# A change to a kernel

A Trainium2 kernel in raw Bass. Each change is traced through the code before it is run; then its result is given, and at the end why.

## The inputs

From the reference program:

~~~python
kernel_name = 'mk_macaron_d1_jaxref_r8_86c20f'
_drawn_inputs = setup_inputs
def setup_inputs(seed: int=0):
    np.random.seed(seed)
    _w = jnp.asarray
    def _L0_attn_setup():
        import jax, jax.numpy as jnp
        import numpy as np
        H = 512
        D = H // 4
        key = jax.random.key(seed)
        k1, k2, k3, k4, k5 = jax.random.split(key, 5)
        x = jax.random.normal(k1, (4, 512, H), dtype=jnp.float32)
        s_in = 1.0 / np.sqrt(H)
        Wqkv = jax.random.normal(k2, (H, 3 * D), dtype=jnp.float32) * s_in
        bqkv = jax.random.normal(k3, (3 * D,), dtype=jnp.float32) * 0.01
        Wo = jax.random.normal(k4, (D, H), dtype=jnp.float32) * (1.0 / np.sqrt(D))
        bo = jax.random.normal(k5, (H,), dtype=jnp.float32) * 0.01
        return {'x': x, 'Wqkv': Wqkv, 'bqkv': bqkv, 'Wo': Wo, 'bo': bo}
    _L0_attn_in = _L0_attn_setup()
    def _L0_ffn_setup():
        import jax, jax.numpy as jnp
        import numpy as np
        DIM = 512
        INTER = 128
        E = 16
        GROUPS = 4
        LIM = 2
        K = 2
        SHARED_INTER = 2 * INTER
        SCALE = 1.0
        key = jax.random.key(seed)
        ks = jax.random.split(key, 16)
        def n(k, shape, s=0.02):
            return jax.random.normal(k, shape, jnp.float32) * s
        return {'x': jax.random.normal(ks[0], (1, 256, DIM), jnp.float32), 'router_w': n(ks[1], (DIM, E)), 'router_b': n(ks[2], (E,)), 'router_bias': n(ks[3], (E,), 1.0), 'ew1': n(ks[4], (E, DIM, INTER)), 'eb1': n(ks[5], (E, INTER)), 'ew2': n(ks[6], (E, DIM, INTER)), 'eb2': n(ks[7], (E, INTER)), 'ew3': n(ks[8], (E, INTER, DIM)), 'eb3': n(ks[9], (E, DIM)), 'sw1': n(ks[10], (DIM, SHARED_INTER)), 'sb1': n(ks[11], (SHARED_INTER,)), 'sw2': n(ks[12], (DIM, SHARED_INTER)), 'sb2': n(ks[13], (SHARED_INTER,)), 'sw3': n(ks[14], (SHARED_INTER, DIM)), 'sb3': n(ks[15], (DIM,))}
    _L0_ffn_in = _L0_ffn_setup()
    _d = {'L0_attn_x': _L0_attn_in['x'], 'L0_attn_Wqkv': _L0_attn_in['Wqkv'], 'L0_attn_bqkv': _L0_attn_in['bqkv'], 'L0_attn_Wo': _L0_attn_in['Wo'], 'L0_attn_bo': _L0_attn_in['bo'], 'L0_ffn_router_w': _L0_ffn_in['router_w'], 'L0_ffn_router_b': _L0_ffn_in['router_b'], 'L0_ffn_router_bias': _L0_ffn_in['router_bias'], 'L0_ffn_ew1': _L0_ffn_in['ew1'], 'L0_ffn_eb1': _L0_ffn_in['eb1'], 'L0_ffn_ew2': _L0_ffn_in['ew2'], 'L0_ffn_eb2': _L0_ffn_in['eb2'], 'L0_ffn_ew3': _L0_ffn_in['ew3'], 'L0_ffn_eb3': _L0_ffn_in['eb3'], 'L0_ffn_sw1': _L0_ffn_in['sw1'], 'L0_ffn_sb1': _L0_ffn_in['sb1'], 'L0_ffn_sw2': _L0_ffn_in['sw2'], 'L0_ffn_sb2': _L0_ffn_in['sb2'], 'L0_ffn_sw3': _L0_ffn_in['sw3'], 'L0_ffn_sb3': _L0_ffn_in['sb3']}
    _x0 = _d['L0_attn_x']
    _d['L0_attn_x'] = jax.random.normal(jax.random.fold_in(jax.random.key(seed), 1), (4, 512, 512), dtype=_x0.dtype)
    del _x0
    return _d
def setup_inputs(seed=0):
    import zlib
    import numpy as np
    out = dict(_drawn_inputs(seed))
    spreads = {}
    factors = {'L0_attn_bqkv': 5.206,
     'L0_attn_bo': 5.815,
     'L0_ffn_router_w': 8.0,
     'L0_ffn_router_b': 198.504,
     'L0_ffn_eb1': 8.0,
     'L0_ffn_eb2': 8.0,
     'L0_ffn_sb1': 33.4,
     'L0_ffn_sb2': 32.104}
    for name, (base, spread) in spreads.items():
        noise = np.random.default_rng([zlib.crc32(name.encode()), seed]).standard_normal(out[name].shape)
        drawn = base * np.exp(spread * noise) if base else spread * noise
        out[name] = jnp.asarray(drawn.astype(out[name].dtype))
    for name, factor in factors.items():
        out[name] = (out[name] * factor).astype(out[name].dtype)
    return out
~~~

## The kernel

This version passes the check below. Parts that the changes do not touch are left out, as marked.

~~~python
import concourse.bass as bass
from concourse import mybir
from contextlib import ExitStack
P = 128
D = 512
KC = D // P
T = 2048
NT = T // P
G = 4
GT = NT // G
GW = GT * P
E = 16
EG = 4
TOPK = 2
FI = 128
SI = 256
SF = SI // P
HD = 128
EPS = 1e-5
SCALE = float(HD) ** -0.5
NB = (TOPK * T + E * (P - 1)) // P
NBP = NB + 1
LOW = -3.0e38
OUTSIDE = 1 << 20
C_ID, C_R, C_B = 0, 128, 256
C_REV16 = C_B + NBP
C_REV4 = C_REV16 + 16
C_THR = C_REV4 + 4
C_TK = C_THR + 16
C_P = C_TK + 32
C_EMOD = C_P + 1
C_MASK = C_EMOD + 1
C_SB1 = C_MASK + 3
C_SB2 = C_SB1 + 2
C_BQKV = C_SB2 + 2
C_RB = C_BQKV + 3
C_RBIAS = C_RB + 16
NKEEP = C_RBIAS + 16
S_TRI, S_SELS, S_SELO, S_SELV, S_B12, S_B3 = 0, 128, 256, 384, 512, 768
NONCE = 768 + 512
def macaron_kernel(nc, x_in, keep_in, once_in, rw_in, w12_in, w3_in, sw12_in, sw3_in, wqkv_in, wo_in, out):
    F32, BF16, I32, U32 = mybir.dt.float32, mybir.dt.bfloat16, mybir.dt.int32, mybir.dt.uint32
    ALU, ACT, AX = mybir.AluOpType, mybir.ActivationFunctionType, mybir.AxisListType
    with ExitStack() as ctx:
        def sb(name, shape, dt=F32):
            return ctx.enter_context(nc.sbuf_tensor(name, shape, dt))
        def sem(name):
            return ctx.enter_context(nc.semaphore(name))
        bank = [ctx.enter_context(nc.psum_tensor(f"bank{i}", [P, 512], F32)) for i in range(8)]
# ... lines 50 to 63 left out
        eoh = sb("eoh", [P, NBP], BF16)
        gates = sb("gates", [P, TOPK, NT])
        eid = sb("eid", [1, NBP], I32)
        gidx = sb("gidx", [P, NBP], U32)
# ... lines 68 to 74 left out
        mhalf = sb("mhalf", [P, GT])
        slot_f = sb("slot_f", [P, TOPK * NT])
        slot_i = sb("slot_i", [P, TOPK * NT], I32)
        r_i = sb("r_i", [P, TOPK * NT], I32)
        b_i = sb("b_i", [P, TOPK * NT], I32)
        r_f = sb("r_f", [P, TOPK * NT])
        b_f = sb("b_f", [P, TOPK * NT])
        nmax = sb("nmax", [P, GT])
        rsum = sb("rsum", [P, GT])
        rinv = sb("rinv", [P, GT])
        s16 = sb("s16", [P, 16 * 6])
        xn = sb("xn", [P, 2, D])
        xT = sb("xT", [P, 3, KC, GW])
        shared = sb("shared", [P, 4 * 512])
        work = sb("work", [P, 5888])
        sh_h = shared[:, 0:1024].rearrange("p (f n) -> p f n", f=SF)
        sh_u = shared[:, 1024:1536]
        yin = shared[:, :].rearrange("p (s k n) -> p s k n", s=2, k=2)
        wqkv = work[:, 0:1536].rearrange("p (c n) -> p c n", c=KC)
        wo = work[:, 1536:2048]
# ... lines 95 to 109 left out
        xn_d = [nc.dram_tensor(f"xn_d{l}", [T, D], F32) for l in range(2)]
        y_d = [nc.dram_tensor(f"y_d{l}", [TOPK * T, D], F32) for l in range(2)]
        keep_in_s, once_s, rw_s, x_s = sem("keep_loaded"), sem("once_loaded"), sem("rw_loaded"), [sem(f"x_loaded{g}") for g in range(G)]
        sw12_s, sw3_s, w12_s, w3_s = sem("sw12_loaded"), sem("sw3_loaded"), sem("w12_loaded"), sem("w3_loaded")
        attw_s = sem("attn_weights_loaded")
        consts_s = sem("consts_ready")
        mhalf_s = sem("mhalf_ready")
        vstep = sem("vector_step")
        var_s = sem("variance_ready")
        rstd_s = sem("rstd_ready")
        xn_s = sem("xn_ready")
        xn_out = [sem("xn_stored0"), sem("xn_stored1")]
        tr_s = sem("transposed")
        trc_s = sem("transposed_copied")
        logit_s = sem("logits_done")
        gu_s = sem("shared_gate_up_done")
        shact_s = sem("shared_act_done")
        shmul_s = sem("shared_mul_done")
        z_s = sem("shared_out_done")
        zc_s = sem("shared_out_copied")
        zadd_s = sem("shared_added")
        lb_s = sem("router_exp_in")
        ex_s = sem("router_exp_done")
        chosen_s = sem("chosen_ready")
        prefix_s = sem("prefix_done")
        onehot_s = sem("onehots_ready")
        table_s = sem("table_done")
        index_s = sem("indices_ready")
        gi_s, si_s = sem("gather_index"), sem("scatter_index")
        got_s = [sem("gathered0"), sem("gathered1")]
        put_s = [sem("scattered0"), sem("scattered1")]
        gT_s, gTc_s = sem("block_transposed"), sem("block_transposed_copied")
        egu_s, esilu_s, eh_s = sem("block_gate_up"), sem("block_silu"), sem("block_h")
        ehT_s, ehTc_s = sem("block_h_transposed"), sem("block_h_transposed_copied")
        ed_s, yo_s = sem("block_down"), sem("block_out_ready")
        yin_s = [sem("results_loaded0"), sem("results_loaded1")]
        ysc_s = sem("results_scaled")
        ysc2_s = sem("results_summed")
        comb_s = sem("combined")
        qkv_s, qkvc_s = sem("qkv_done"), sem("qkv_copied")
        sc_s, nmax_s, exp_s, prob_s = sem("scores_done"), sem("row_max_ready"), sem("exp_done"), sem("probs_ready")
        pv_s, pvc_s, o_s, att_s = sem("pv_done"), sem("pv_copied"), sem("attn_out_done"), sem("attn_added")
        out_s = sem("out_stored")
        LN_ORDER = [("f0", 0), ("f0", 1), ("f0", 2), ("f0", 3), ("a", 0), ("a", 1), ("f1", 0), ("a", 2), ("f1", 1),
                    ("a", 3), ("f1", 2), ("f1", 3)]
        LN_AT = {key: GT * n for n, key in enumerate(LN_ORDER)}
        TR_ORDER = [("f0", 0), ("f0", 1), ("f0", 2), ("f0", 3), ("a", 0), ("a", 1), ("p", 0), ("f1", 0), ("a", 2), ("p", 1),
                    ("f1", 1), ("a", 3), ("p", 2), ("f1", 2), ("p", 3), ("f1", 3)]
        TR_AT = {key: GT * n for n, key in enumerate(TR_ORDER)}
        def stores_before(kind, g, i):
            n = 0
            for key in LN_ORDER:
                for j in range(GT):
                    if key == (kind, g) and j == i:
                        return n
                    if key[0] != "a" and j % 2 == i % 2:
                        n += 1
        XT_SLOT = {("f0", g): g % 3 for g in range(G)} | {("a", g): 2 for g in range(G)} | {("f1", g): g % 3 for g in range(G)}
        SH = lambda l, g: l * G + g
        block = ctx.enter_context(nc.Block())
        @block.sync
        def _(sp):
            def store_xn(l, g):
                for i in range(GT):
                    j = LN_AT[f"f{l}", g] + i
                    t = g * GT + i
                    sp.wait_ge(xn_s, j + 1)
                    sp.dma_start(xn_d[l][t * P:(t + 1) * P, :], xn[:, i % 2, :]).then_inc(xn_out[i % 2], 16)
            def load_results(l, g):
                yv = y_d[l].rearrange("(k t p) n -> t p k n", k=TOPK, p=P)
                for i in range(GT):
                    n = l * NT + g * GT + i
                    if n % NT == 0:
                        for s in range(2):
                            sp.wait_ge(put_s[s], 16 * (l + 1) * ((NB + 1 - s) // 2))
                        sp.wait_ge(z_s, GT * G * (l + 1))
                        sp.wait_ge(shmul_s, SF * G * (l + 1))
                    if n % NT >= 2:
                        sp.wait_ge(comb_s, n - 1)
                    sp.dma_start(yin[:, i % 2, :, :], yv[g * GT + i]).then_inc(yin_s[i % 2], 16)
            def store_out(g):
                for t in range(g * GT, (g + 1) * GT):
                    sp.wait_ge(comb_s, NT + t + 1)
                    sp.dma_start(out[t * P:(t + 1) * P, :], x[:, t, :]).then_inc(out_s, 16)
            xv = x_in.rearrange("(t p) n -> p t n", p=P)
            sp.dma_start(x[:, 0:GT, :], xv[:, 0:GT, :]).then_inc(x_s[0], 16)
            sp.dma_start(keep[:, :], keep_in).then_inc(keep_in_s, 16)
            sp.dma_start(rw[:, :, :], rw_in).then_inc(rw_s, 16)
            sp.dma_start(sw12[:, :, :], sw12_in).then_inc(sw12_s, 16)
            sp.dma_start(x[:, GT:2 * GT, :], xv[:, GT:2 * GT, :]).then_inc(x_s[1], 16)
            sp.dma_start(work[:, 0:NONCE], once_in).then_inc(once_s, 16)
            sp.dma_start(sw3[:, :, :], sw3_in).then_inc(sw3_s, 16)
            for g in range(2, G):
                sp.dma_start(x[:, g * GT:(g + 1) * GT, :], xv[:, g * GT:(g + 1) * GT, :]).then_inc(x_s[g], 16)
            store_xn(0, 0)
            for g in range(1, G):
                store_xn(0, g)
            sp.wait_ge(index_s, 1)
            sp.dma_start(wqkv, wqkv_in).then_inc(attw_s, 16)
            sp.dma_start(wo, wo_in).then_inc(attw_s, 16)
            load_results(0, 0)
            load_results(0, 1)
            load_results(0, 2)
            store_xn(1, 0)
            load_results(0, 3)
            store_xn(1, 1)
            store_xn(1, 2)
            store_xn(1, 3)
            for g in range(G):
                load_results(1, g)
                if g:
                    store_out(g - 1)
            store_out(G - 1)
            sp.wait_ge(out_s, 16 * NT)
        @block.gpsimd
        def _(pool):
            def rsqrt(n):
                pool.wait_ge(var_s, n + 1)
                pool.tensor_tensor(rstd[:, :], veps[:, :], mhalf[:, :], ALU.pow).then_inc(rstd_s, 1)
            def shared_part(l, g):
                u = SH(l, g)
                for f in range(SF):
                    pool.wait_ge(shact_s, u * 2 * SF + 2 * f + 2)
                    pool.tensor_tensor(sh_h[:, f, :], sh_h[:, f, :], sh_u, ALU.mult).then_inc(shmul_s, 1)
                for i in range(GT):
                    t = g * GT + i
                    pool.wait_ge(zc_s, u * GT + i + 1)
                    pool.tensor_tensor(x[:, t, :], x[:, t, :], sh_z[:, i % 2, :], ALU.add).then_inc(zadd_s, 1)
            def combine(l, g):
                for i in range(GT):
                    t = g * GT + i
                    n = l * NT + t
                    pool.wait_ge(yin_s[i % 2], 16 * (n // 2 + 1))
                    if n % NT == 0:
                        pool.wait_ge(zadd_s, GT * G * (l + 1))
                    for k in range(TOPK):
                        pool.tensor_scalar(yin[:, i % 2, k, :], yin[:, i % 2, k, :], gates[:, k, t:t + 1], None,
                                           ALU.mult).then_inc(ysc_s, 1)
                    pool.wait_ge(ysc_s, TOPK * n + 2)
                    pool.tensor_tensor(yin[:, i % 2, 0, :], yin[:, i % 2, 0, :], yin[:, i % 2, 1, :], ALU.add).then_inc(ysc2_s, 1)
                    pool.wait_ge(ysc2_s, n + 1)
                    pool.tensor_tensor(x[:, t, :], x[:, t, :], yin[:, i % 2, 0, :], ALU.add).then_inc(comb_s, 1)
            last_token, last_result = pool.to_reg(T - 1), pool.to_reg(TOPK * T - 1)
            def gather(l, b, q, s):
                pool.tensor_copy(gi[:, s:s + 1], gidx[:, bass.ds(b, 1)]).then_inc(gi_s, 1)
                pool.drain()
                pool.indirect_dma_start(xg[:, s, :], None, xn_d[l][:, :], bass.IndirectOffsetOnAxis(ap=gi[:, s:s + 1], axis=0),
                                        bounds_check=last_token, oob_is_err=False).then_inc(got_s[s], 16)
            def scatter(l, b, s):
                pool.wait_ge(yo_s, l * NB + b + 1)
                pool.tensor_copy(si[:, s:s + 1], sidx[:, bass.ds(b, 1)]).then_inc(si_s, 1)
                pool.drain()
                pool.indirect_dma_start(y_d[l][:, :], bass.IndirectOffsetOnAxis(ap=si[:, s:s + 1], axis=0), yo[:, s, :], None,
                                        bounds_check=last_result, oob_is_err=False).then_inc(put_s[s], 16)
            def experts(l):
                pool.wait_ge(index_s, l + 1)
                for s in range(2):
                    pool.wait_ge(xn_out[s], 16 * (l + 1) * NT // 2)
                gather(l, 0, 0, 0)
                gather(l, 1, 0, 1)
                with pool.Fori(0, NB - 3, 2) as b:
                    for s in range(2):
                        pool.wait_ge(gT_s, b + (l * NB + s + 1))
                        gather(l, b + (s + 2), 0, s)
                        scatter(l, b + s, s)
                for b in range(NB - 3, NB):
                    s = b % 2
                    if b + 2 < NB:
                        pool.wait_ge(gT_s, l * NB + b + 1)
                        gather(l, b + 2, 0, s)
                    scatter(l, b, s)
            pool.memset(mhalf[:, :], -0.5).then_inc(mhalf_s, 1)
            pool.wait_ge(mhalf_s, 1)
            rsqrt(0)
            rsqrt(1)
            shared_part(0, 0)
            rsqrt(2)
            rsqrt(3)
            for g in range(1, G):
                shared_part(0, g)
            experts(0)
            combine(0, 0)
            rsqrt(4)
            combine(0, 1)
            rsqrt(5)
            rsqrt_n = 6
            for g in range(1, G):
                if g + 1 < G:
                    combine(0, g + 1)
                rsqrt(rsqrt_n)
                rsqrt_n += 1
                if g + 1 < G:
                    rsqrt(rsqrt_n)
                    rsqrt_n += 1
            rsqrt(rsqrt_n)
            for g in range(G):
                shared_part(1, g)
            experts(1)
            for g in range(G):
                combine(1, g)
        @block.scalar
        def _(act):
            def copy_T(kind, g, i):
                key = (kind, g)
                k = TR_AT[key] + i
                act.wait_ge(tr_s, k + 1)
                if kind == "p":
                    dst = pT[:, i % 2, :, :]
                else:
                    dst = xT[:, XT_SLOT[key], :, i * P:(i + 1) * P]
                nc.scalar.activation(dst, bank[k % 2][:, :].rearrange("p (c n) -> p c n", c=KC), ACT.Copy).then_inc(trc_s, 1)
            def shared_part(l, g):
                u = SH(l, g)
                for f in range(SF):
                    act.wait_ge(gu_s, u * 2 * SF + 2 * f + 1)
                    if u:
                        act.wait_ge(z_s, u * GT)
                    nc.scalar.activation(sh_h[:, f, :], bank[3][:, :], ACT.Silu, bias=keep[:, C_SB1 + f:C_SB1 + f + 1]).then_inc(shact_s, 1)
                    act.wait_ge(gu_s, u * 2 * SF + 2 * f + 2)
                    if u or f:
                        act.wait_ge(shmul_s, u * SF + f)
                    nc.scalar.activation(sh_u, bank[4][:, :], ACT.Identity, bias=keep[:, C_SB2 + f:C_SB2 + f + 1]).then_inc(shact_s, 1)
                for i in range(GT):
                    n = u * GT + i
                    act.wait_ge(z_s, n + 1)
                    if n >= 2:
                        act.wait_ge(zadd_s, n - 1)
                    nc.scalar.activation(sh_z[:, i % 2, :], bank[6 + i % 2][:, :], ACT.Copy, scale=0.5).then_inc(zc_s, 1)
            def attn_copies(g, n):
                act.wait_ge(qkv_s, 3 * g + n + 1)
                if n < 2:
                    nc.scalar.activation([qT, kT][n], bank[3 + n][:, :], ACT.Identity, bias=keep[:, C_BQKV + n:C_BQKV + n + 1]).then_inc(qkvc_s, 1)
                else:
                    nc.scalar.activation(v, bank[5][:, :].rearrange("p (t n) -> p t n", t=GT), ACT.Copy).then_inc(qkvc_s, 1)
            def exp(g, i):
                act.wait_ge(nmax_s, g * GT + i + 1)
                nc.scalar.activation(prob[:, i % 2, :], bank[3 + i % 2][:, :], ACT.Exp, bias=nmax[:, i:i + 1], scale=SCALE,
                                     accum_out=rsum[:, i:i + 1]).then_inc(exp_s, 1)
            def copy_pv(g, i):
                n = g * GT + i
                act.wait_ge(pv_s, n + 1)
                nc.scalar.activation(oT[:, i % 2, :], bank[6][:, 0:P], ACT.Copy).then_inc(pvc_s, 1)
            def softmax_part(g):
# ... lines 353 to 361 left out
            def router_exp(l):
                act.wait_ge(lb_s, l + 1)
                nc.scalar.activation(work[:, 0:NT * E], work[:, 0:NT * E], ACT.Exp).then_inc(ex_s, 1)
            def block_act(l, b, s):
                q = l * NB + b
                act.wait_ge(egu_s, q + 1)
                nc.scalar.activation(e_silu[:, s, :], bank[3 + s][:, 0:FI], ACT.Silu).then_inc(esilu_s, 1)
            def block_copy_T(l, b, s):
                act.wait_ge(gT_s, b + (l * NB + 1))
                nc.scalar.activation(xgT[:, s, :, :], bank[s][:, :].rearrange("p (c n) -> p c n", c=KC), ACT.Copy).then_inc(gTc_s, 1)
            def experts(l):
                block_copy_T(l, 0, 0)
                with act.Fori(0, NB - 1, 2) as b:
                    for s in range(2):
                        block_act(l, b + s, s)
                        block_copy_T(l, b + (s + 1), 1 - s)
                block_act(l, NB - 1, 0)
            act.wait_ge(keep_in_s, 16)
            for i in range(GT):
                copy_T("f0", 0, i)
            act.dma_start(w12[:, :, :], w12_in).then_inc(w12_s, 16)
            act.dma_start(w3[:, :], w3_in).then_inc(w3_s, 16)
            act.wait_ge(consts_s, 1)
            shared_part(0, 0)
            for g in range(1, G):
                for i in range(GT):
                    copy_T("f0", g, i)
            router_exp(0)
            for g in range(1, G):
# ... lines 391 to 400 left out
            for g in range(1, G):
                last = g == G - 1
                attn_copies(g, 0)
                if not last:
                    copy_T("f1", g - 1, 0)
                    copy_T("f1", g - 1, 1)
                attn_copies(g, 1)
                if not last:
                    copy_T("f1", g - 1, 2)
                    copy_T("f1", g - 1, 3)
                attn_copies(g, 2)
                for i in range(GT):
                    copy_T(*(("f1", g - 1) if last else ("a", g + 1)), i)
                softmax_part(g)
            shared_part(1, 0)
            for i in range(GT):
                copy_T("f1", 3, i)
            router_exp(1)
            for g in range(1, G):
# ... lines 420 to 422 left out
        def _(pe):
            def fill_T(kind, g, i):
                k = TR_AT[kind, g] + i
                pe.wait_ge(xn_s, LN_AT[kind, g] + i + 1)
                if k >= 2:
                    pe.wait_ge(trc_s, k - 1)
                for c in range(KC):
                    ins = pe.transpose(bank[k % 2][:, c * P:(c + 1) * P], xn[:, i % 2, c * P:(c + 1) * P], ident)
                ins.then_inc(tr_s, 1)
            def router(l, g, i):
                key = (f"f{l}", g)
                t = g * GT + i
                pe.wait_ge(trc_s, TR_AT[key] + i + 1)
                for c in range(KC):
                    ins = pe.matmul(bank[2][:, t * E:(t + 1) * E], xT[:, XT_SLOT[key], c, i * P:(i + 1) * P], rw[:, c, :],
                                    start=(c == 0), stop=(c == KC - 1))
                if i == GT - 1:
                    ins.then_inc(logit_s, 1)
            def ffn_tiles(l, g, tiles, flush=False):
                for i in tiles:
                    fill_T(f"f{l}", g, i)
                    if i:
                        router(l, g, i - 1)
                if flush:
                    router(l, g, GT - 1)
            def shared_part(l, g):
                u = SH(l, g)
                src = xT[:, XT_SLOT[f"f{l}", g], :, :]
                for m in range(2 * SF):
                    if u * 2 * SF + m >= 2:
                        pe.wait_ge(shact_s, u * 2 * SF + m - 1)
                    col = (m // 2) * P + (m % 2) * SI
                    for c in range(KC):
                        ins = pe.matmul(bank[3 + m % 2][:, :], sw12[:, c, col:col + P], src[:, c, :], start=(c == 0), stop=(c == KC - 1))
                    ins.then_inc(gu_s, 1)
                pe.wait_ge(shmul_s, (u + 1) * SF)
                for i in range(GT):
                    n = u * GT + i
                    if n >= 2:
                        pe.wait_ge(zc_s, n - 1)
                    if l and g == 0 and i == 1:
                        pe.wait_ge(att_s, NT)
                    o = bank[6 + i % 2][:, :]
                    pe.matmul(o, sel_sb3[:, :], b3[:, :], start=True, stop=False)
                    for f in range(SF):
                        ins = pe.matmul(o, sh_h[:, f, i * P:(i + 1) * P], sw3[:, f, :], start=False, stop=(f == SF - 1))
                    ins.then_inc(z_s, 1)
            def prefix(l):
                chosen = work[:, 4480:4608].bitcast(BF16)
                pe.wait_ge(chosen_s, l + 1)
                pe.matmul(bank[0][:, 0:NT * E], tri[:, :], chosen, start=True, stop=True)
                pe.matmul(bank[1][:, 0:NT * E], ones[:, :], chosen, start=True, stop=True).then_inc(prefix_s, 1)
            def table(l):
                ohr = work[:, 0:2048].bitcast(BF16)
                obv = work[:, 2048:2048 + 48 * 32].bitcast(BF16)
                pe.wait_ge(onehot_s, l + 1)
                for n in range(TOPK * NT):
                    ins = pe.matmul(bank[0][:, 0:2 * NBP], ohr[:, n * P:(n + 1) * P], obv[:, n * 2 * NBP:(n + 1) * 2 * NBP],
                                    start=(n == 0), stop=(n == TOPK * NT - 1))
                ins.then_inc(table_s, 1)
            def qkv(g, n):
# ... lines 484 to 501 left out
            def scores(g, i):
                if i == 0:
                    pe.wait_ge(qkvc_s, 3 * g + 2)
                if i >= 2:
                    pe.wait_ge(exp_s, g * GT + i - 1)
                pe.matmul(bank[3 + i % 2][:, :], qT[:, i * P:(i + 1) * P], kT, start=True, stop=True).then_inc(sc_s, 1)
            def probs_T(g, i):
                k = TR_AT["p", g] + i
                pe.wait_ge(prob_s, g * GT + i + 1)
                pe.wait_ge(trc_s, k - 1)
                for t in range(GT):
                    ins = pe.transpose(bank[k % 2][:, t * P:(t + 1) * P], prob[:, i % 2, t * P:(t + 1) * P], ident)
                ins.then_inc(tr_s, 1)
# ... lines 515 to 523 left out
            def out_proj(g, i):
                n = g * GT + i
                pe.wait_ge(pvc_s, n + 1)
                if n:
                    pe.wait_ge(att_s, n)
                pe.matmul(bank[7][:, :], sel_bo[:, :], b3[:, :], start=True, stop=False)
                pe.matmul(bank[7][:, :], oT[:, i % 2, :], wo, start=False, stop=True).then_inc(o_s, 1)
# ... lines 531 to 543 left out
            def block_T(l, b, s, q16):
                pe.wait_ge(got_s[s], q16)
                pe.wait_ge(gTc_s, b + (l * NB - 1)) if not (l == 0 and isinstance(b, int) and b < 2) else None
                for c in range(KC):
                    ins = pe.transpose(bank[s][:, c * P:(c + 1) * P], xg[:, s, c * P:(c + 1) * P], ident)
                ins.then_inc(gT_s, 1)
            def block_gate_up(l, b, s):
                e = pe.value_load(eid[0:1, bass.ds(b, 1)], min_val=0, max_val=E - 1)
                pe.wait_ge(gTc_s, b + (l * NB + 1))
                if not (l == 0 and isinstance(b, int) and b < 2):
                    pe.wait_ge(eh_s, b + (l * NB - 1))
                o = bank[3 + s][:, 0:2 * FI]
# ... lines 556 to 559 left out
            def block_h_T(l, b, s):
                pe.wait_ge(eh_s, b + (l * NB + 1))
                if not (l == 0 and isinstance(b, int) and b == 0):
                    pe.wait_ge(ehTc_s, b + l * NB)
                pe.transpose(bank[5][:, 0:P], e_h[:, s, :], ident).then_inc(ehT_s, 1)
            def block_down(l, b, s):
                e = pe.value_load(eid[0:1, bass.ds(b, 1)], min_val=0, max_val=E - 1)
                pe.wait_ge(ehTc_s, b + (l * NB + 1))
                if not (l == 0 and isinstance(b, int) and b < 2):
                    pe.wait_ge(yo_s, b + (l * NB - 1))
                o = bank[6 + s][:, :]
                pe.matmul(o, eoh[:, bass.ds(b, 1)].to_broadcast([P, P]), b3[:, :], start=True, stop=False)
                pe.matmul(o, e_hT[:, s, :], w3[:, bass.ds(e * D, D)], start=False, stop=True).then_inc(ed_s, 1)
            def experts(l):
                pe.wait_ge(index_s, l + 1)
                if l == 0:
                    pe.wait_ge(w12_s, 16)
                    pe.wait_ge(w3_s, 16)
                base = [16 * l * ((NB + 1 - s) // 2) for s in range(2)]
                block_T(l, 0, 0, base[0] + 16)
                block_gate_up(l, 0, 0)
                block_T(l, 1, 1, base[1] + 16)
                block_h_T(l, 0, 0)
                block_gate_up(l, 1, 1)
                block_T(l, 2, 0, base[0] + 32)
                pe.wait_ge(zc_s, NT * (l + 1))
                block_down(l, 0, 0)
                block_h_T(l, 1, 1)
                with pe.Fori(2, NB - 1, 2) as b:
                    block_gate_up(l, b, 0)
                    block_T(l, b + 1, 1, b * 8 + (base[1] + 16))
                    block_down(l, b - 1, 1)
                    block_h_T(l, b, 0)
                    block_gate_up(l, b + 1, 1)
                    block_T(l, b + 2, 0, b * 8 + (base[0] + 32))
                    block_down(l, b, 0)
                    block_h_T(l, b + 1, 1)
                block_gate_up(l, NB - 1, 0)
                block_down(l, NB - 2, 1)
                block_h_T(l, NB - 1, 0)
                block_down(l, NB - 1, 0)
# ... lines 601 to 629 left out
                if not last:
                    ffn_tiles(1, g - 1, (2, 3), True)
                qkv(g, 2)
                if last:
                    ffn_tiles(1, g - 1, range(GT), True)
                else:
                    for i in range(GT):
                        fill_T("a", g + 1, i)
                softmax_part(g)
            shared_part(1, 0)
            ffn_tiles(1, 3, range(GT), True)
            shared_part(1, 1)
            prefix(1)
            shared_part(1, 2)
            table(1)
            shared_part(1, 3)
            experts(1)
        @block.vector
        def _(ve):
            steps = [0]
            def settle(ins):
                steps[0] += 1
                ins.then_inc(vstep, 1)
                ve.wait_ge(vstep, steps[0])
            def kc(c, n):
                return keep[:, c:c + n]
            def norm(kind, g):
                n = LN_AT[kind, g] // GT
                if kind == "f0":
                    ve.wait_ge(x_s[g], 16)
                elif kind == "a":
                    ve.wait_ge(comb_s, (g + 1) * GT)
                for i in range(GT):
                    ins = ve.bn_stats(st6[:, i, :], x[:, g * GT + i, :])
                settle(ins)
                for i in range(GT):
                    ins = ve.bn_aggr(mv[:, i, :], st6[:, i, :])
                settle(ins)
                ve.tensor_scalar(veps[:, :], mv[:, :, 1], EPS, None, ALU.add).then_inc(var_s, 1)
                ve.wait_ge(rstd_s, n + 1)
                for i in range(GT):
                    j = LN_AT[kind, g] + i
                    if j >= 2:
                        before = LN_ORDER[(j - 2) // GT]
                        ve.wait_ge(tr_s, TR_AT[before] + (j - 2) % GT + 1)
                        if stores_before(kind, g, i):
                            ve.wait_ge(xn_out[i % 2], 16 * stores_before(kind, g, i))
                    ve.tensor_scalar(xn[:, i % 2, :], x[:, g * GT + i, :], mv[:, i, 0:1], rstd[:, i:i + 1], ALU.subtract,
                                     ALU.mult).then_inc(xn_s, 1)
            def attn(g):
                def row_max(i):
                    ve.wait_ge(sc_s, g * GT + i + 1)
                    settle(ve.tensor_reduce(rinv[:, i:i + 1], bank[3 + i % 2][:, :], AX.X, ALU.max))
                    ve.tensor_scalar(nmax[:, i:i + 1], rinv[:, i:i + 1], -SCALE, None, ALU.mult).then_inc(nmax_s, 1)
                def scale(i):
                    ve.wait_ge(exp_s, g * GT + i + 1)
                    settle(ve.reciprocal(rinv[:, i:i + 1], rsum[:, i:i + 1]))
                    ve.tensor_scalar(prob[:, i % 2, :], prob[:, i % 2, :], rinv[:, i:i + 1], None, ALU.mult).then_inc(prob_s, 1)
                def add(i):
                    t = g * GT + i
                    ve.wait_ge(o_s, t + 1)
                    ve.tensor_tensor(x[:, t, :], x[:, t, :], bank[7][:, :], ALU.add).then_inc(att_s, 1)
# ... lines 692 to 703 left out
            def first_max(out, vals, tmp, red, rev, shape):
                n = shape[-1]
                settle(ve.tensor_reduce(red, vals, AX.X, ALU.max))
                settle(ve.tensor_tensor(tmp, vals, red.unsqueeze(2).to_broadcast(shape), ALU.is_equal))
                settle(ve.tensor_tensor(tmp, tmp, rev, ALU.mult))
                settle(ve.tensor_reduce(red, tmp, AX.X, ALU.max))
                settle(ve.tensor_tensor(out, tmp, red.unsqueeze(2).to_broadcast(shape), ALU.is_equal))
            NE = NT * E
            A = [work[:, n * NE:(n + 1) * NE] for n in range(8)]
            te = lambda a: a.rearrange("p (t e) -> p t e", e=E)
            S3 = [P, NT, E]
            def route_choose(l):
# ... lines 716 to 725 left out
                settle(ve.reciprocal(red, red))
                settle(ve.tensor_tensor(te(sc), te(lg), red.unsqueeze(2).to_broadcast(S3), ALU.mult))
                settle(ve.tensor_tensor(te(sc), te(sc), kc(C_RBIAS, E).unsqueeze(1).to_broadcast(S3), ALU.add))
                sh4 = [P, NT, EG]
# ... lines 730 to 732 left out
                settle(ve.tensor_copy(gk, g1))
                settle(ve.scalar_tensor_tensor(out=gm, in0=g1, scalar=LOW, in1=gm, op0=ALU.mult, op1=ALU.add))
                first_max(g1, gm, gt_, red, rev4, sh4)
                settle(ve.tensor_tensor(gk, gk, g1, ALU.add))
                settle(ve.tensor_scalar(gk, gk, -1.0, -LOW, ALU.add, ALU.mult))
                s64 = [P, NT * EG, E // EG]
                settle(ve.tensor_tensor(ms.rearrange("p (a b) -> p a b", b=E // EG), sc.rearrange("p (a b) -> p a b", b=E // EG),
                                        gk.rearrange("p t j -> p (t j)").unsqueeze(2).to_broadcast(s64), ALU.add))
                rev16 = kc(C_REV16, E).unsqueeze(1).to_broadcast(S3)
                for k in range(TOPK):
                    first_max(te(oh[k]), te(ms), te(tmp), red, rev16, S3)
                    settle(ve.tensor_tensor(tmp, oh[k], sc, ALU.mult))
                    settle(ve.tensor_reduce(red, te(tmp), AX.X, ALU.add))
                    if k == 0:
                        settle(ve.scalar_tensor_tensor(out=ms, in0=oh[0], scalar=LOW, in1=ms, op0=ALU.mult, op1=ALU.add))
                    settle(ve.tensor_scalar(gates[:, k, :], red, 0.5, None, ALU.mult))
                chosen = work[:, 4480:4608].bitcast(BF16)
                ve.tensor_tensor(chosen, oh[0], oh[1], ALU.add).then_inc(chosen_s, 1)
            def route_slots(l):
                oh = [A[4], A[5]]
                tot = [work[:, 6 * NE + n * 384:6 * NE + (n + 1) * 384].rearrange("p (t e) -> p t e", e=E) for n in range(2)]
                PAD = 8
                cnt, nblk, start, tmp16, end = (s16[:, 16 * n:16 * n + 16] for n in range(1, 6))
                cmp = A[0].rearrange("p (a b) -> p a b", b=16)
                slot = te(A[1])
                ve.wait_ge(prefix_s, l + 1)
                ve.memset(tot[0][:, 0:PAD, :], 0.0)
                ve.memset(tot[1][:, 0:PAD, :], 0.0)
                settle(ve.tensor_copy(tot[0][:, PAD:, :], te(bank[1][:, 0:NE])))
                for n, d in enumerate((1, 2, 4, 8)):
                    a, b = tot[n % 2], tot[1 - n % 2]
                    settle(ve.tensor_tensor(b[:, PAD:, :], a[:, PAD:, :], a[:, PAD - d:PAD + NT - d, :], ALU.add))
                incl = tot[0]
                settle(ve.tensor_copy(cnt, incl[:, PAD + NT - 1, :]))
                sh = [P, E, 16]
                settle(ve.tensor_tensor(cmp, cnt.unsqueeze(2).to_broadcast(sh), kc(C_THR, 16).unsqueeze(1).to_broadcast(sh), ALU.is_gt))
                settle(ve.tensor_reduce(nblk, cmp, AX.X, ALU.add))
                settle(ve.tensor_tensor(cmp, kc(C_THR, 16).unsqueeze(2).to_broadcast(sh), kc(C_THR, 16).unsqueeze(1).to_broadcast(sh), ALU.is_gt))
                settle(ve.tensor_tensor(cmp, cmp, nblk.unsqueeze(1).to_broadcast(sh), ALU.mult))
                settle(ve.tensor_reduce(start, cmp, AX.X, ALU.add))
                settle(ve.tensor_tensor(end, start, nblk, ALU.add))
                settle(ve.tensor_scalar(start, start, float(P), None, ALU.mult))
                settle(ve.tensor_tensor(slot, te(bank[0][:, 0:NE]), incl[:, PAD - 1:PAD + NT - 1, :], ALU.add))
                settle(ve.tensor_tensor(slot, slot, start.unsqueeze(1).to_broadcast(S3), ALU.add))
                for k in range(TOPK):
                    settle(ve.tensor_tensor(te(A[2]), slot, te(oh[k]), ALU.mult))
                    settle(ve.tensor_reduce(slot_f[:, k * NT:(k + 1) * NT], te(A[2]), AX.X, ALU.add))
                settle(ve.tensor_copy(slot_i[:, :], slot_f[:, :]))
                settle(ve.tensor_scalar(r_i[:, :], slot_i[:, :], P - 1, None, ALU.bitwise_and))
                settle(ve.tensor_scalar(b_i[:, :], slot_i[:, :], 7, None, ALU.logical_shift_right))
                settle(ve.tensor_copy(r_f[:, :], r_i[:, :]))
                settle(ve.tensor_copy(b_f[:, :], b_i[:, :]))
                ecmp = work[:, 2048:2048 + NBP * E].rearrange("p (b e) -> p b e", e=E)
                she = [P, NBP, E]
                eb = work[:, 3072:3072 + NBP]
                settle(ve.tensor_tensor(ecmp, kc(C_B, NBP).unsqueeze(2).to_broadcast(she), end.unsqueeze(1).to_broadcast(she), ALU.is_ge))
                settle(ve.tensor_reduce(eb, ecmp, AX.X, ALU.add))
                settle(ve.tensor_scalar(eb, eb, float(E - 1), None, ALU.min))
                settle(ve.tensor_copy(eid[0:1, :], eb[0:1, :]))
                settle(ve.tensor_scalar(eoh[:, :], eb, keep[:, C_EMOD:C_EMOD + 1], None, ALU.is_equal))
                NK = TOPK * NT
                ohr = work[:, 0:2048].bitcast(BF16).rearrange("p (n r) -> p n r", r=P)
                obv = work[:, 2048:2048 + NBP * NK].bitcast(BF16).rearrange("p (n v b) -> p n v b", v=2, b=NBP)
                shb = [P, NK, NBP]
                settle(ve.tensor_tensor(ohr, kc(C_R, P).unsqueeze(1).to_broadcast([P, NK, P]), r_f[:, :].unsqueeze(2).to_broadcast([P, NK, P]), ALU.is_equal))
                ob = work[:, 3584:3584 + NBP * NK // 2].bitcast(BF16).rearrange("p (n b) -> p n b", b=NBP)
                settle(ve.tensor_tensor(ob, kc(C_B, NBP).unsqueeze(1).to_broadcast(shb), b_f[:, :].unsqueeze(2).to_broadcast(shb), ALU.is_equal))
                settle(ve.tensor_tensor(obv[:, :, 0, :], ob, kc(C_TK, NK).unsqueeze(2).to_broadcast(shb), ALU.mult))
                ve.tensor_scalar(obv[:, :, 1, :], ob, keep[:, C_P:C_P + 1], None, ALU.mult).then_inc(onehot_s, 1)
            def route_index(l):
                tk, pos, row, none = (work[:, 64 * n:64 * n + NBP] for n in range(4))
                ri = work[:, 256:256 + NBP].bitcast(I32)
                ni = work[:, 320:320 + NBP].bitcast(I32)
                ve.wait_ge(table_s, l + 1)
                settle(ve.tensor_copy(tk, bank[0][:, 0:NBP]))
                settle(ve.tensor_scalar(none, tk, 0.0, float(OUTSIDE), ALU.is_equal, ALU.mult))
                settle(ve.tensor_scalar(row, tk, -1.0, float(P), ALU.add, ALU.mult))
                settle(ve.tensor_tensor(row, row, bank[0][:, NBP:2 * NBP], ALU.add))
                settle(ve.tensor_scalar(row, row, 0.0, None, ALU.max))
                settle(ve.tensor_tensor(pos, row, none, ALU.add))
                settle(ve.tensor_copy(sidx[:, :], pos))
                settle(ve.tensor_scalar(pos, row, float(T), -float(T), ALU.is_ge, ALU.mult))
                settle(ve.tensor_tensor(row, row, pos, ALU.add))
                settle(ve.tensor_tensor(row, row, none, ALU.add))
                ve.tensor_copy(gidx[:, :], row).then_inc(index_s, 1)
            def block_h(l, b, s):
                ve.wait_ge(esilu_s, b + (l * NB + 1))
                ve.tensor_tensor(e_h[:, s, :], e_silu[:, s, :], bank[3 + s][:, FI:2 * FI], ALU.mult).then_inc(eh_s, 1)
            def block_hT(l, b, s):
                ve.wait_ge(ehT_s, b + (l * NB + 1))
                ve.tensor_copy(e_hT[:, s, :], bank[5][:, 0:P]).then_inc(ehTc_s, 1)
            def block_out(l, b, s, q16=None):
                ve.wait_ge(ed_s, b + (l * NB + 1))
                if q16 is not None:
                    ve.wait_ge(put_s[s], q16)
                ve.tensor_copy(yo[:, s, :], bank[6 + s][:, :]).then_inc(yo_s, 1)
            def experts(l):
                base = [16 * l * ((NB + 1 - s) // 2) for s in range(2)]
                block_h(l, 0, 0)
                block_hT(l, 0, 0)
                block_h(l, 1, 1)
                block_out(l, 0, 0, base[0] or None)
                block_hT(l, 1, 1)
                block_h(l, 2, 0)
                block_out(l, 1, 1, base[1] or None)
                block_hT(l, 2, 0)
                with ve.Fori(3, NB - 1, 2) as b:
                    block_h(l, b, 1)
                    block_out(l, b - 1, 0, b * 8 + (base[0] - 8))
                    block_hT(l, b, 1)
                    block_h(l, b + 1, 0)
                    block_out(l, b, 1, b * 8 + (base[1] - 8))
                    block_hT(l, b + 1, 0)
                block_out(l, NB - 1, 0, base[0] + 8 * (NB - 1))
            norm("f0", 0)
            once = lambda c, n: work[:, c:c + n]
            ve.wait_ge(once_s, 16)
# ... lines 850 to 856 left out
            NR = 2 * FI + D
# ... lines 858 to 863 left out
            settle(ve.tensor_tensor(raw, raw, mid, ALU.subtract))
            m = [keep[:, C_MASK + n:C_MASK + n + 1] for n in range(3)]
            settle(ve.tensor_scalar(acc, hi, m[0], None, ALU.mult))
            settle(ve.scalar_tensor_tensor(out=acc, in0=mid, scalar=m[1], in1=acc, op0=ALU.mult, op1=ALU.add))
            settle(ve.scalar_tensor_tensor(out=acc, in0=raw, scalar=m[2], in1=acc, op0=ALU.mult, op1=ALU.add))
            settle(ve.tensor_copy(b12[:, :], acc[:, 0:2 * FI]))
            ve.tensor_copy(b3[:, :], acc[:, 2 * FI:NR]).then_inc(consts_s, 1)
            for g in range(1, G):
                norm("f0", g)
            route_choose(0)
            route_slots(0)
            route_index(0)
            experts(0)
            norm("a", 0)
            norm("a", 1)
            attn(0)
            for g in range(1, G):
                norm("f1", g - 1)
                if g + 1 < G:
                    norm("a", g + 1)
                attn(g)
            norm("f1", G - 1)
            route_choose(1)
            route_slots(1)
            route_index(1)
            experts(1)
def kernel(**inputs):
    import numpy as np
    import concourse.bacc as bacc
    from concourse.bass_utils import run_bass_kernel_spmd
    a = {k.removeprefix("L0_"): np.asarray(v, dtype=None) for k, v in inputs.items()}
    f32 = np.float32
    keep = np.zeros((P, NKEEP), f32)
    p = np.arange(P)
    keep[:, C_ID:C_ID + P] = np.eye(P, dtype=f32)
    keep[:, C_R:C_R + P] = np.arange(P)
    keep[:, C_B:C_B + NBP] = np.arange(NBP)
    keep[:, C_REV16:C_REV16 + 16] = 16 - np.arange(16)
    keep[:, C_REV4:C_REV4 + 4] = 4 - np.arange(4)
    keep[:, C_THR:C_THR + 16] = P * np.arange(16)
    keep[:, C_TK:C_TK + 32] = 1 + np.arange(32)
    keep[:, C_P] = p
    keep[:, C_EMOD] = np.where(p < 3 * E, p % E, -1)
    part = np.full(P, -1)
    part[:3 * E] = np.arange(3 * E) // E
    part[3 * E:3 * E + 9] = np.arange(9) % 3
    for n in range(3):
        keep[:, C_MASK + n] = part == n
    keep[:, C_SB1:C_SB1 + 2] = a["ffn_sb1"].reshape(SF, P).T
    keep[:, C_SB2:C_SB2 + 2] = a["ffn_sb2"].reshape(SF, P).T
    keep[:, C_BQKV:C_BQKV + 3] = a["attn_bqkv"].reshape(3, HD).T
    keep[:, C_RB:C_RB + E] = a["ffn_router_b"]
    keep[:, C_RBIAS:C_RBIAS + E] = a["ffn_router_bias"]
    once = np.zeros((P, NONCE), f32)
    once[:, S_TRI:S_TRI + P] = p[:, None] < p[None, :]
    once[3 * E:3 * E + 3, S_SELS:S_SELS + P] = 1
    once[3 * E + 3:3 * E + 6, S_SELO:S_SELO + P] = 1
    once[3 * E + 6:3 * E + 9, S_SELV:S_SELV + P] = 1
    for n in range(3):
        once[n * E:(n + 1) * E, S_B12:S_B12 + FI] = a["ffn_eb1"]
        once[n * E:(n + 1) * E, S_B12 + FI:S_B12 + 2 * FI] = a["ffn_eb2"]
        once[n * E:(n + 1) * E, S_B3:S_B3 + D] = a["ffn_eb3"]
    once[3 * E:3 * E + 3, S_B3:S_B3 + D] = a["ffn_sb3"]
    once[3 * E + 3:3 * E + 6, S_B3:S_B3 + D] = a["attn_bo"]
    once[3 * E + 6:3 * E + 9, S_B12:S_B12 + HD] = a["attn_bqkv"][2 * HD:]
    chunks = lambda w: w.reshape(-1, P, w.shape[-1]).transpose(1, 0, 2)
    both = np.stack([a["ffn_ew1"], a["ffn_ew2"]], axis=2)
    arrays = {
        "x_in": a["attn_x"].reshape(T, D),
        "keep_in": keep,
        "once_in": once,
        "rw_in": chunks(a["ffn_router_w"]),
        "w12_in": both.reshape(E, KC, P, 2 * FI).transpose(2, 1, 0, 3).reshape(P, KC, E * 2 * FI),
        "w3_in": a["ffn_ew3"].transpose(1, 0, 2).reshape(P, E * D),
        "sw12_in": chunks(np.concatenate([a["ffn_sw1"], a["ffn_sw2"]], axis=1)),
        "sw3_in": chunks(a["ffn_sw3"]),
        "wqkv_in": chunks(a["attn_Wqkv"]),
        "wo_in": a["attn_Wo"],
    }
    arrays = {k: np.ascontiguousarray(v) for k, v in arrays.items()}
    nc = bacc.Bacc("TRN2", target_bir_lowering=False, num_devices=1)
    ins = [nc.dram_tensor(k, v.shape, mybir.dt.from_np(v.dtype), kind="ExternalInput").ap() for k, v in arrays.items()]
    out = nc.dram_tensor("out", (T, D), mybir.dt.float32, kind="ExternalOutput").ap()
    macaron_kernel(nc, *ins, out)
    r = run_bass_kernel_spmd(nc, [arrays], core_ids=[0])
    return r.results[0]["out"].reshape(G, GW, D)
~~~

## The check

Each version is built for the chip and then run in the instruction-level simulator with its race detector on. The run must end, and the outputs must be finite and agree with the reference within bounds. A version can fail by a data race, a semaphore race, a deadlock, NaN or inf, wrong values, a read of memory that it has not written, or a refusal by the build. The simulator fills memory that was never written with NaN and refuses most reads of bytes that still belong to an earlier tile.

## Change 1, to the kernel above

~~~diff
--- before.py
+++ after.py
@@ -136,6 +136,7 @@
         table_s = sem("table_done")
         index_s = sem("indices_ready")
         gi_s, si_s = sem("gather_index"), sem("scatter_index")
+        started_s = sem("indirect_dmas_started")
         got_s = [sem("gathered0"), sem("gathered1")]
         put_s = [sem("scattered0"), sem("scattered1")]
         gT_s, gTc_s = sem("block_transposed"), sem("block_transposed_copied")
@@ -143,8 +144,6 @@
         ehT_s, ehTc_s = sem("block_h_transposed"), sem("block_h_transposed_copied")
         ed_s, yo_s = sem("block_down"), sem("block_out_ready")
         yin_s = [sem("results_loaded0"), sem("results_loaded1")]
-        ysc_s = sem("results_scaled")
-        ysc2_s = sem("results_summed")
         comb_s = sem("combined")
         qkv_s, qkvc_s = sem("qkv_done"), sem("qkv_copied")
         sc_s, nmax_s, exp_s, prob_s = sem("scores_done"), sem("row_max_ready"), sem("exp_done"), sem("probs_ready")
@@ -169,12 +168,6 @@
         block = ctx.enter_context(nc.Block())
         @block.sync
         def _(sp):
-            def store_xn(l, g):
-                for i in range(GT):
-                    j = LN_AT[f"f{l}", g] + i
-                    t = g * GT + i
-                    sp.wait_ge(xn_s, j + 1)
-                    sp.dma_start(xn_d[l][t * P:(t + 1) * P, :], xn[:, i % 2, :]).then_inc(xn_out[i % 2], 16)
             def load_results(l, g):
                 yv = y_d[l].rearrange("(k t p) n -> t p k n", k=TOPK, p=P)
                 for i in range(GT):
@@ -201,20 +194,13 @@
             sp.dma_start(sw3[:, :, :], sw3_in).then_inc(sw3_s, 16)
             for g in range(2, G):
                 sp.dma_start(x[:, g * GT:(g + 1) * GT, :], xv[:, g * GT:(g + 1) * GT, :]).then_inc(x_s[g], 16)
-            store_xn(0, 0)
-            for g in range(1, G):
-                store_xn(0, g)
             sp.wait_ge(index_s, 1)
             sp.dma_start(wqkv, wqkv_in).then_inc(attw_s, 16)
             sp.dma_start(wo, wo_in).then_inc(attw_s, 16)
             load_results(0, 0)
             load_results(0, 1)
             load_results(0, 2)
-            store_xn(1, 0)
             load_results(0, 3)
-            store_xn(1, 1)
-            store_xn(1, 2)
-            store_xn(1, 3)
             for g in range(G):
                 load_results(1, g)
                 if g:
@@ -235,30 +221,18 @@
                     t = g * GT + i
                     pool.wait_ge(zc_s, u * GT + i + 1)
                     pool.tensor_tensor(x[:, t, :], x[:, t, :], sh_z[:, i % 2, :], ALU.add).then_inc(zadd_s, 1)
-            def combine(l, g):
-                for i in range(GT):
-                    t = g * GT + i
-                    n = l * NT + t
-                    pool.wait_ge(yin_s[i % 2], 16 * (n // 2 + 1))
-                    if n % NT == 0:
-                        pool.wait_ge(zadd_s, GT * G * (l + 1))
-                    for k in range(TOPK):
-                        pool.tensor_scalar(yin[:, i % 2, k, :], yin[:, i % 2, k, :], gates[:, k, t:t + 1], None,
-                                           ALU.mult).then_inc(ysc_s, 1)
-                    pool.wait_ge(ysc_s, TOPK * n + 2)
-                    pool.tensor_tensor(yin[:, i % 2, 0, :], yin[:, i % 2, 0, :], yin[:, i % 2, 1, :], ALU.add).then_inc(ysc2_s, 1)
-                    pool.wait_ge(ysc2_s, n + 1)
-                    pool.tensor_tensor(x[:, t, :], x[:, t, :], yin[:, i % 2, 0, :], ALU.add).then_inc(comb_s, 1)
             last_token, last_result = pool.to_reg(T - 1), pool.to_reg(TOPK * T - 1)
             def gather(l, b, q, s):
                 pool.tensor_copy(gi[:, s:s + 1], gidx[:, bass.ds(b, 1)]).then_inc(gi_s, 1)
-                pool.drain()
+                pool.wait_ge(gi_s, b + (l * NB + 1))
+                pool.sem_inc(started_s)
                 pool.indirect_dma_start(xg[:, s, :], None, xn_d[l][:, :], bass.IndirectOffsetOnAxis(ap=gi[:, s:s + 1], axis=0),
                                         bounds_check=last_token, oob_is_err=False).then_inc(got_s[s], 16)
             def scatter(l, b, s):
                 pool.wait_ge(yo_s, l * NB + b + 1)
                 pool.tensor_copy(si[:, s:s + 1], sidx[:, bass.ds(b, 1)]).then_inc(si_s, 1)
-                pool.drain()
+                pool.wait_ge(si_s, b + (l * NB + 1))
+                pool.sem_inc(started_s)
                 pool.indirect_dma_start(y_d[l][:, :], bass.IndirectOffsetOnAxis(ap=si[:, s:s + 1], axis=0), yo[:, s, :], None,
                                         bounds_check=last_result, oob_is_err=False).then_inc(put_s[s], 16)
             def experts(l):
@@ -288,25 +262,11 @@
             for g in range(1, G):
                 shared_part(0, g)
             experts(0)
-            combine(0, 0)
-            rsqrt(4)
-            combine(0, 1)
-            rsqrt(5)
-            rsqrt_n = 6
-            for g in range(1, G):
-                if g + 1 < G:
-                    combine(0, g + 1)
-                rsqrt(rsqrt_n)
-                rsqrt_n += 1
-                if g + 1 < G:
-                    rsqrt(rsqrt_n)
-                    rsqrt_n += 1
-            rsqrt(rsqrt_n)
+            for n in range(G, len(LN_ORDER)):
+                rsqrt(n)
             for g in range(G):
                 shared_part(1, g)
             experts(1)
-            for g in range(G):
-                combine(1, g)
         @block.scalar
         def _(act):
             def copy_T(kind, g, i):
@@ -317,6 +277,9 @@
                     dst = pT[:, i % 2, :, :]
                 else:
                     dst = xT[:, XT_SLOT[key], :, i * P:(i + 1) * P]
+                if kind in ("f0", "f1"):
+                    t = g * GT + i
+                    act.dma_start(xn_d[int(kind[1])][t * P:(t + 1) * P, :], xn[:, i % 2, :]).then_inc(xn_out[i % 2], 16)
                 nc.scalar.activation(dst, bank[k % 2][:, :].rearrange("p (c n) -> p c n", c=KC), ACT.Copy).then_inc(trc_s, 1)
             def shared_part(l, g):
                 u = SH(l, g)
@@ -653,11 +616,23 @@
                 ve.wait_ge(vstep, steps[0])
             def kc(c, n):
                 return keep[:, c:c + n]
+            def combine(l, g):
+                for i in range(GT):
+                    t = g * GT + i
+                    n = l * NT + t
+                    ve.wait_ge(yin_s[i % 2], 16 * (n // 2 + 1))
+                    if n % NT == 0:
+                        ve.wait_ge(zadd_s, GT * G * (l + 1))
+                    settle(ve.scalar_tensor_tensor(out=x[:, t, :], in0=yin[:, i % 2, 0, :], scalar=gates[:, 0, t:t + 1],
+                                                   in1=x[:, t, :], op0=ALU.mult, op1=ALU.add))
+                    ve.scalar_tensor_tensor(out=x[:, t, :], in0=yin[:, i % 2, 1, :], scalar=gates[:, 1, t:t + 1],
+                                            in1=x[:, t, :], op0=ALU.mult, op1=ALU.add).then_inc(comb_s, 1)
             def norm(kind, g):
                 n = LN_AT[kind, g] // GT
                 if kind == "f0":
                     ve.wait_ge(x_s[g], 16)
                 elif kind == "a":
+                    combine(0, g)
                     ve.wait_ge(comb_s, (g + 1) * GT)
                 for i in range(GT):
                     ins = ve.bn_stats(st6[:, i, :], x[:, g * GT + i, :])
@@ -887,6 +862,8 @@
             route_slots(1)
             route_index(1)
             experts(1)
+            for g in range(G):
+                combine(1, g)
 def kernel(**inputs):
     import numpy as np
     import concourse.bacc as bacc
~~~

### Trace

1. The hunks, in order.
 a. A new semaphore `started_s`; `ysc_s` and `ysc2_s` are dropped.
 b. Sync loses `store_xn` (reads `xn`, writes `xn_d`, waits `xn_s`, increments `xn_out`) and its calls.
 c. Pool loses `combine` (yin, gates, x; `yin_s`, `zadd_s`, `comb_s`).
 d. `gather` and `scatter`: `pool.drain()` becomes a wait on `gi_s` or `si_s`, plus `sem_inc(started_s)`.
 e. Pool's tail becomes `rsqrt` for n = 4..11, then `shared_part(1, g)`, then `experts(1)`.
 f. Scalar's `copy_T` issues the `xn` store for kinds f0 and f1.
 g. Vector gains `combine`, called from `norm("a", g)` and, for l=1, at the end.

2. Semaphore names. `ysc_s` and `ysc2_s` were used only in the removed Pool `combine`; no other printed line uses them. `started_s` is incremented and no printed line waits on it, so it cannot block anything.

3. Removed sync stores. The wait that goes with them is `sp.wait_ge(xn_s, j + 1)`. The replacement on Scalar follows `act.wait_ge(tr_s, k + 1)`. Does that order the DMA after Vector's write of `xn`? `fill_T` waits `xn_s >= LN_AT + i + 1` before the transposes, and the last transpose increments `tr_s`. So the chain is Vector write, `xn_s`, PE transpose, `tr_s`, DMA. For f0 group 0 tile 0: `xn_s` 1, `tr_s` 1. For f1 group 3 tile 3: LN index 47, `xn_s` 48; TR index 63, `tr_s` 64. Slot `i % 2` and rows `t*P` match the old store.

4. Number of stores. f0 groups 0 to 3 are copied in printed lines, 16 tiles. For f1, g=1 and g=2 copy groups 0 and 1, g=3 copies group 2 through `("f1", g - 1) if last`, and group 3 follows `shared_part(1, 0)`. That is 32 stores, 8 per slot per layer. Pool's `16 * (l + 1) * NT // 2` asks 128 and then 256 per slot, which is what arrives.

5. Can two stores in flight fill one `xn_out` wait? The Trainium skill, in "DMA: Bandwidth & Descriptors", warns that two in-flight DMAs sharing a semaphore can satisfy a threshold early. Store order is that of f keys in `TR_ORDER`, the same as in `LN_ORDER`. For tile 2 of f0 group 0, `stores_before` is 1, so Vector waits `xn_out[0] >= 16` before rewriting slot 0; only then do `xn_s`, `tr_s` and the second store follow. For tile 0 of f1 group 0 it is 8, hence 128. For tile 0 of a2 it is 10, hence 160. Each slot has one store in flight at a time; the same wait protects `xn` from overwriting during a store.

6. Deadlock through the move: Vector now waits on stores issued by Scalar at the copy. Tile 4 (f0 group 1 tile 0) needs store 2, issued in Scalar's opening loop. Tile 6 needs store 4, issued only after Scalar's `shared_part(0, 0)`. What does that need? `consts_s`, given before `norm("f0", 1)`; PE's gate/up matmuls and its output matmuls, which raise `z_s`; Pool's products and additions. Pool reaches `shared_part(0, 0)` after `rsqrt(1)`, which needs `var_s >= 2`; Vector gives this before its tile loop. Could PE be stuck at tile 6 first? `fill_T` at k=6 already waits `trc_s >= 5`, the copy of tile 4, next to the store. The store adds no PE requirement that the copy did not already impose.

7. The same in the attention phase. At g=1, `norm("f1", 0)` tile 2 waits for the store of tile 0, which Scalar issues after `attn_copies(1, 0)`. That needs `qkv_s >= 4` from a1's transposes, and Vector finished a1's norm and `attn(0)` earlier. Tiles 0 and 1 of f1 are available without Scalar. For g=3, stores of f1 group 2 follow `attn_copies(3, 2)` and precede `softmax_part(3)`; Vector's `attn(3)` follows that norm, so nothing earlier needs it. For f1 group 3, tile 2 waits for a store after `shared_part(1, 0)`; PE's wait `att_s >= NT` is met by `attn(3)`, ahead of that norm, and Pool's `rsqrt(11)` needs `var_s` 12, given before the tile loop. The bodies of `qkv`, `attn` and `softmax_part` are partly left out; no printed line closes a cycle.

8. Gather counts. NB = (4096 + 2032) // 128 = 47. Gathers 0 and 1 are followed by the loop b = 0, 2, ..., 42, making gathers 2 to 45, and the tail b=44 makes 46: 47 in all. The wait asks `b + l*NB + 1`: 1 for the first, 3 for the loop's first, 47 for the last, 48 for layer 1's first. Each equals the number of increments so far. Scatters do 0..43 in the loop and 44..46 in the tail, 47 likewise.

9. Does dropping the drain expose `gi` or `si`? The increment is attached to `tensor_copy`. The skill page "GPSIMD Engine Reference" says completion comes when all eight cores' writes have landed, and asks for a wait on the producer's completion semaphore where a Pool instruction reads partitions that a different core wrote in the preceding one. The new wait provides that before the index is read.

10. Could the next copy overwrite an index still in use? Gather b+2 waits `gT_s >= b + 1`; that transpose waited on `got_s`, so gather b is finished. For scatter 2, `yo_s >= 3` comes from `block_out(l, 2, 0)`, whose q16 at loop b=3 is 24 + 0 - 8 = 16, so scatter 0 has landed. In layer 1, base is 384 and 368, so the first two blocks wait for all layer-0 scatters. No overwrite remains. Expressions of b plus a constant already serve `yo_s` and `bass.ds`. The Trainium skill does not say whether `sem_inc` has this form.

11. Vector's `combine`. Trip n=0: `yin_s[0] >= 16`, `zadd_s >= 16`; n=15: `yin_s[1] >= 128`; n=16: `yin_s[0] >= 144`, `zadd_s >= 32`; n=31: 256. Sync loads tile n after `comb_s >= n - 1`, so one load per slot is in flight. Each `comb_s` increment is on the second instruction, the last reader of the slot. Between the two instructions on `x[:, t, :]` stands `settle`, and `norm` then waits `comb_s >= (g + 1) * GT` before `bn_stats`. The result is x + y0·g0 + y1·g1, the former sum in another rounding order.

12. Operands. `gates[:, k, t:t + 1]` is [P, 1] fp32, written under `settle` in `route_choose`; both tensors are fp32 SBUF tiles over all partitions, and `out` equals `in1` exactly. The form with a pointer scalar is already used for `m[1]`. `route_choose(1)` rewrites gates later on the same engine, well after the last layer-0 combine.

13. Does the move break sharing of `shared` between yin and sh_h? Layer-0 combine of group 3 precedes a3's norm, whose `xn_s` leads to PE and to Scalar's `copy_T("a", 3)`, ahead of `shared_part(1, 0)`. In layer 1 the loads wait on `put_s`, `z_s >= 32` and `shmul_s >= 16`.

14. Wait cycle over combine: sync's layer-0 loads now run with nothing between them but `comb_s`. `load_results(0, 2)` pauses at n=10 until combine of tile 8, reached in `norm("a", 2)`; nothing else needed sits behind it on sync. Pool's `rsqrt(4)` and later need only `var_s`. At the end, `combine(1, g)` follows `experts(1)`; sync needs all scatters, which Pool issues on `yo_s`, and `store_out` waits 17 to 32 on `comb_s`. No cycle.

15. Weighing: no fault follows from the printed lines. The riskiest new access is the Scalar-issued read of `xn`, ordered by `xn_s` then `tr_s` before it and by `ve.wait_ge(xn_out[i % 2], ...)` after it. The remaining doubt is the builder's form of `sem_inc` and the omitted attention lines. The forecast is that the version passes.

Verdict before the run: it passes the check (chance of passing: 84 in 100).

### Result

The version passed the check.

## Why change 1 passed

A near version deadlocked:

~~~text
DeadlockException: Deadlock detected!
simulate(): machine quiescent with 31 timeline(s) still parked — deadlock:
  core 0 I-119: parked on SemWait { wait: SyncWait { sync_type: semaphore, id: 154, ant_name: Some("combined"), wait_mode: sem_ge_imm, wait_value: Some(9), wait_reg: None }, receive_overhead_ns: 0 }
  core 0 I-1913: parked on SemWait { wait: SyncWait { sync_type: semaphore, id: 117, ant_name: Some("xn_ready"), wait_mode: sem_ge_imm, wait_value: Some(27), wait_reg: None }, receive_overhead_ns: 12 }
[cut]
~~~

From that version to this one:

~~~diff
--- before.py
+++ after.py
@@ -169,10 +169,4 @@
         @block.sync
         def _(sp):
-            def store_xn(l, g):
-                for i in range(GT):
-                    j = LN_AT[f"f{l}", g] + i
-                    t = g * GT + i
-                    sp.wait_ge(xn_s, j + 1)
-                    sp.dma_start(xn_d[l][t * P:(t + 1) * P, :], xn[:, i % 2, :]).then_inc(xn_out[i % 2], 16)
             def load_results(l, g):
                 yv = y_d[l].rearrange("(k t p) n -> t p k n", k=TOPK, p=P)
@@ -201,7 +195,4 @@
             for g in range(2, G):
                 sp.dma_start(x[:, g * GT:(g + 1) * GT, :], xv[:, g * GT:(g + 1) * GT, :]).then_inc(x_s[g], 16)
-            store_xn(0, 0)
-            for g in range(1, G):
-                store_xn(0, g)
             sp.wait_ge(index_s, 1)
             sp.dma_start(wqkv, wqkv_in).then_inc(attw_s, 16)
@@ -210,9 +201,5 @@
             load_results(0, 1)
             load_results(0, 2)
-            store_xn(1, 0)
             load_results(0, 3)
-            store_xn(1, 1)
-            store_xn(1, 2)
-            store_xn(1, 3)
             for g in range(G):
                 load_results(1, g)
@@ -291,4 +278,7 @@
                 else:
                     dst = xT[:, XT_SLOT[key], :, i * P:(i + 1) * P]
+                if kind in ("f0", "f1"):
+                    t = g * GT + i
+                    act.dma_start(xn_d[int(kind[1])][t * P:(t + 1) * P, :], xn[:, i % 2, :]).then_inc(xn_out[i % 2], 16)
                 nc.scalar.activation(dst, bank[k % 2][:, :].rearrange("p (c n) -> p c n", c=KC), ACT.Copy).then_inc(trc_s, 1)
             def shared_part(l, g):
~~~

The place where this could most easily have broken is the store of the f1 tiles, because `combine(0, 2)` now runs on Vector inside `norm("a", 2)`, which comes after `norm("f1", 0)`.

In the near version sync ran `load_results(0, 2)` before `store_xn(1, 0)`. At n = 10 it waits `comb_s` >= 9, which is the parked wait on "combined". The ninth increment is tile 8, combined in `norm("a", 2)`. Vector is still in `norm("f1", 0)`: tiles 0 and 1 raise `xn_s` to 26. Tile 2 needs `xn_out[0]` >= 144, hence the store of tile 0, which sits behind the parked sync load. The wait for "xn_ready" 27 fits PE's `fill_T` for tile 2. Vector's own wait is likely; the message is cut before it.

Here `copy_T` issues `act.dma_start(xn_d[int(kind[1])]...` on Scalar after `tr_s`, so sync's pause at n = 10 holds back no store. Vector finishes `norm("f1", 0)`, reaches the combine of tile 8 and frees sync. The rule, in-order waits on one queue, comes from the code and the message.

Before change 1, Pool ran `combine(0, 2)` ahead of `rsqrt(6)`, so tile 8 did not depend on that store.

On a chip. No chip run of this version is shown, and a pass in the simulator leaves that open.

The trace in hindsight. The forecast was right. Step 14 decided it: sync pauses at n = 10 for tile 8, and "nothing else needed sits behind it on sync"; step 7 supplies the other half, the Scalar-issued store of f1 tile 0. The trace did not spell out that the old sync position of the stores would close a cycle, but its two steps cover it. The pass settles the doubt about `sem_inc` for the builder, and shows no deadlock through the omitted attention lines. Steps 6, 7 and 13 rested in part on left-out lines: PE's main sequence and the bodies of `qkv`, `attn` and `softmax_part`.

To carry over. When a computation moves to another engine's queue, recheck each DMA queue that waits on its result: list what stands behind that wait, and test whether the new producer must first see one of those DMAs finish.
